# A change to a kernel

A Trainium2 kernel in raw Bass. Each change is traced through the code before it is run; then its result is given, and at the end why.

## The inputs

From the reference program:

~~~python
kernel_name = 'mk_gnn_ffn_d1_gnn_r32_d85fd0'
~~~

The reference program's inputs, by name, type and shape:

~~~text
x: float32 [625, 512]
src: int32 [10625]
dst: int32 [10625]
edge_type_8: int32 [10625]
L0_gnn_W_self: float32 [512, 512]
L0_gnn_b_self: float32 [512]
L0_gnn_W_rel: float32 [16, 512, 512]
L0_gnn_b_rel: float32 [16, 512]
L0_ffn_router_w: float32 [16, 512]
L0_ffn_gate_w: float32 [16, 512, 1024]
L0_ffn_up_w: float32 [16, 512, 1024]
L0_ffn_down_w: float32 [16, 1024, 512]
~~~

## The kernel

This version passes the check below. Parts that the changes do not touch are left out, as marked.

~~~python
from contextlib import ExitStack
import concourse.bass as bass
from concourse import mybir
F32 = mybir.dt.float32
F32R = mybir.dt.float32r
F16 = mybir.dt.float16
I32 = mybir.dt.int32
U32 = mybir.dt.uint32
ALU = mybir.AluOpType
ACT = mybir.ActivationFunctionType
AX = mybir.AxisListType
P = 128
N, D = 625, 512
TP, T = 125, 5
KC = D // P
R = 8
E = 10625
EP, EC = 125, 85
# ... lines 19 to 22 left out
IN_DIR = [sum(T * c for d, _, _, c in SPANS if d == way) for way in range(2)]
# ... lines 24 to 26 left out
HOT, HOT_SETS = 5, 3
LISTS = ((1, 5.5), (18, 2.5))
# ... lines 29 to 34 left out
NX, F = 16, 1024
SLOTS = T * P
FC = F // P
MAXOV = (2 * N - NX) // P
TILES = NX + MAXOV
LISTED = TILES + 1
FIXED = 1
AHEAD = 8
GROUPS = NX + FIXED
MAIN = 112
LN_EPS = 1e-5
def build(nc, x, src, dst, edge_type, w_self, b_self, w_rel, b_rel, router_w, gate_w, up_w, down_w, out):
    ctx = ExitStack()
    with ctx:
        def sb(name, shape, dt, c=ctx):
            return c.enter_context(nc.sbuf_tensor(name, shape, dt))
        def ps(name, shape, dt, c):
            return c.enter_context(nc.psum_tensor(name, shape, dt))
# ... lines 53 to 59 stand in the diff
        xn_whole = sb("xn_whole", [P, T, D], F32)
        xn = xn_whole[0:TP]
        logits = sb("logits", [TP, T, NX], F32)
# ... lines 63 to 66 left out
        before = sb("before", [TP, TP], F16)
        ones16 = sb("ones16", [TP, TP], F16)
        slot_iota = sb("slot_iota", [TP, P], F16)
# ... lines 70 to 75 stand in the diff
        x_loaded, edge_loaded, small_loaded = sem("x_loaded"), sem("edge_loaded"), sem("small_loaded")
        first_w_loaded, carry_loaded, xt_ready = sem("first_w_loaded"), sem("carry_loaded"), sem("xt_ready")
        bias_loaded, bias_hi, bias_ready = sem("bias_loaded"), sem("bias_hi"), sem("bias_ready")
        var_ready, root_ready, scale_ready, ln_ready = sem("var_ready"), sem("root_ready"), sem("scale_ready"), sem("ln_ready")
        tr_full, tr_hi = sem("tr_full"), sem("tr_hi")
        hot_ready, totals_full, totals_ready = sem("hot_ready"), sem("totals_full"), sem("totals_ready")
        ranks_full, ranks_taken, counts_full = sem("ranks_full"), sem("ranks_taken"), sem("counts_full")
        gathered = [sem(f"gathered{i}") for i in range(ROWS)]
        steps = sem("steps")
# ... lines 85 to 96 left out
        spare_cleared = sem("spare_cleared")
        ln2_stored, gap_ready, exp_ready = sem("ln2_stored"), sem("gap_ready"), sem("exp_ready")
        mask_ready, rank_full, places_ready = sem("mask_ready"), sem("rank_full"), sem("places_ready")
        slots_full, slots_ready, list_ready = sem("slots_full"), sem("slots_ready"), sem("list_ready")
# ... lines 101 to 106 left out
        token_rows_ready, rows_seen, tokens_loaded = sem("token_rows_ready"), sem("rows_seen"), sem("tokens_loaded")
        xt_full, xt_hi_ready, xt_lo_ready = sem("xt_full"), sem("xt_hi_ready"), sem("xt_lo_ready")
        silu_ready, hid_ready = sem("silu_ready"), sem("hid_ready")
        ht_full, ht_hi_ready, ht_lo_ready = sem("ht_full"), sem("ht_hi_ready"), sem("ht_lo_ready")
        y_copied, y_added, all_added = sem("y_copied"), sem("y_added"), sem("all_added")
# ... lines 112 to 117 stand in the diff
            instruction.then_inc(chain[name], 1)
            engine.wait_ge(chain[name], steps_done[name])
        with ExitStack() as g:
# ... lines 121 to 142 left out
            with ExitStack() as f:
# ... lines 144 to 153 left out
                shift = sb("shift", [TP, T], F32, f)
# ... lines 155 to 157 left out
                totals = sb("totals", [EC, BUCKETS], F16, f)
# ... lines 159 to 165 stand in the diff
                p_ranks = ps("p_ranks", [P, 3, 512], F32, f)
# ... lines 167 to 175 left out
                def _(sp):
# ... lines 177 to 186 left out
                    for t in range(T):
                        sp.dma_start(carry[:, t], b_self.rearrange("(a d) -> a d", a=1).to_broadcast([TP, D])).then_inc(carry_loaded, 16)
                    sp.dma_start(router_t[:], router_w.rearrange("(c p) e -> p c e", p=P)).then_inc(small_loaded, 16)
# ... lines 190 to 199 stand in the diff
                @block.gpsimd
                def _(pool):
                    q = nc.gpsimd
                    q.memset(bias_f[:], 0.0).then_inc(edge_consts, 1)
                    q.iota(iota_i[:], [[1, P]], base=0, channel_multiplier=0).then_inc(consts_ready, 1)
# ... lines 205 to 227 left out
                    q.tensor_copy(seg_iota[:], iota_i[:, 1:1 + TP])
# ... lines 229 to 234 stand in the diff
                    q.tensor_copy(tile_iota[:], iota_i[0:1, 0:LISTED])
# ... lines 236 to 294 left out
                    def ranks(k):
                        d, n, past = PARTS_OF[k]
                        dve.wait_ge(ranks_full, k + 1)
                        into = rank_part[:] if k == 2 else place_in[:, d]
                        v.tensor_reduce(into, p_ranks[0:EP, 0:past - n, 0:T * EC].rearrange("p n (b c) -> p c n b", b=T),
                                        AX.XY, ALU.max).then_inc(ranks_taken, 1)
# ... lines 301 to 367 left out
                    def ranks(k):
                        _, n, past = PARTS_OF[k]
                        if k:
                            pe.wait_ge(ranks_taken, k)
                        for s in range(n, past):
                            in_span = bucket_hot[:, T * s:T * (s + 1)].rearrange("p b c -> p (b c)")
                            m.matmul(p_ranks[0:EP, s - n, 0:T * EC], before[:], in_span, start=True, stop=False)
                            m.matmul(p_ranks[0:EP, s - n, 0:T * EC], big16[:], in_span, start=False, stop=False)
                            for b in range(T):
                                i = m.matmul(p_ranks[0:EP, s - n, b * EC:(b + 1) * EC],
                                             totals[:, T * s + b:T * s + b + 1].to_broadcast([EC, EP]), before[0:EC, 0:EC],
                                             start=False, stop=(b == T - 1))
                        i.then_inc(ranks_full, 1)
# ... lines 381 to 680 left out
        with ExitStack() as g:
            stage = {"g": stage_gate[:], "u": sb("stage_up", [P, KC, F], F32, g)[:],
                     "d": sb("stage_down", [P, FC, D], F32, g)[:]}
# ... lines 684 to 690 stand in the diff
            share = sb("share", [P, LISTED], F32, g)
            xs_hi = sb("xs_hi", [P, KC, P], F32R, g)
            xs_lo = sb("xs_lo", [P, KC, P], F32R, g)
            silu = sb("silu", [P, F], F32, g)
            hid = sb("hid", [P, F], F32, g)
            gate_ahead = sb("gate_ahead", [P, 2 * F], F32, g)
# ... lines 697 to 701 left out
            picked = sb("picked", [TP, 2, T, NX], F32, g)
            rest_whole = sb("rest_whole", [P, T, NX], F32, g)
            rest = rest_whole[0:TP]
            spare = rest_whole[:].rearrange("p t e -> p (t e)")
# ... lines 706 to 730 stand in the diff
            tile_column = sb("tile_column", [1, LISTED], I32, g)
            later_tiles = sb("later_tiles", [1, 1], I32, g)
# ... lines 733 to 735 left out
            def half(ap, k, i):
# ... lines 737 to 744 left out
            with ExitStack() as f:
                p_gate = ps("p_gate", [P, F], F32, f)
                p_up = ps("p_up", [P, F], F32, f)
                p_ht = ps("p_ht", [P, F], F32, f)
# ... lines 749 to 756 stand in the diff
                    def load(k, e, i):
                        sp.dma_start(half(stage[k], k, i), w_piece(k, e, i)).then_inc(loaded[k][i], 16)
# ... lines 759 to 765 stand in the diff
                        for i in range(2):
                            sp.wait_ge(split_lo[k], 2 * e - 1 + i)
                            load(k, expert, i)
# ... lines 769 to 776 stand in the diff
                    for part in (slice(0, MAIN), slice(MAIN, TP)):
# ... lines 778 to 783 stand in the diff
                            sp.wait_ge(split_lo[k], 2 * e - 1 + i)
                            sp.sem_inc(split_seen, 1)
# ... lines 786 to 797 left out
                        reload_or_keep("u", e + 2)
# ... lines 799 to 804 stand in the diff
                        next_tiles(e)
# ... lines 806 to 808 left out
                    expert = listed(AHEAD + 1)
# ... lines 810 to 821 left out
                def _(pool):
                    q = nc.gpsimd
                    def gather(e):
                        pool.wait_ge(token_rows_ready, e)
# ... lines 826 to 846 stand in the diff
                    pool.sem_inc(all_added, 1)
                @block.vector
                def _(dve):
                    v = nc.vector
                    v.memset(mask[:, T], 0.0)
                    def low(k, e, i):
# ... lines 853 to 860 stand in the diff
                        dve.wait_ge(done["u"], e + 1)
                        for i in range(2):
                            dve.wait_ge(silu_ready, 2 * e + i + 1)
                            v.tensor_tensor(hid[:, i * 512:(i + 1) * 512], silu[:, i * 512:(i + 1) * 512], p_up[:, i * 512:(i + 1) * 512],
                                            ALU.mult).then_inc(hid_ready, 1)
                    def h_low(e):
                        for i in range(2):
                            dve.wait_ge(ht_hi_ready, 2 * e + i + 1)
# ... lines 869 to 874 stand in the diff
                    for c in range(2):
                        src_logits = logits[:] if c == 0 else rest
                        link("dve", dve, v.tensor_reduce(best[:, c], src_logits, AX.X, ALU.max))
                        link("dve", dve, v.tensor_tensor(cand[:], src_logits, wide(best[:, c]), ALU.not_equal))
                        link("dve", dve, v.scalar_tensor_tensor(cand[:], cand[:], float(NX), iota, ALU.mult, ALU.add))
# ... lines 880 to 957 stand in the diff
                        x_low(e)
# ... lines 959 to 962 left out
                    def body(e, nth):
# ... lines 964 to 967 left out
                        next_inputs(e + 1)
# ... lines 969 to 985 stand in the diff
# ... lines 986 to 993 left out
                def _(act):
                    s = nc.scalar
                    def high(k, e, i, past=False):
                        if is_ahead(k, e):
                            act.wait_ge(ahead_loaded[i], 16)
                        elif k == "g" and past:
                            act.wait_ge(loaded[k][i], 16 * e)
                        else:
                            act.wait_ge(loaded[k][i], 16 * e + 16)
                        s.copy(half(w_hi[k][:], k, i), staged(k, e, i)).then_inc(split_hi[k], 1)
# ... lines 1004 to 1016 stand in the diff
                        if not (isinstance(e, int) and e == 0):
                            act.wait_ge(hid_ready, 2 * e)
                        for i in range(2):
                            s.activation(silu[:, i * 512:(i + 1) * 512], p_gate[:, i * 512:(i + 1) * 512], ACT.Silu).then_inc(silu_ready, 1)
# ... lines 1021 to 1024 left out
                    def y_copy(e, first):
                        column = listed(tile_column, e, T * NX - 1)
# ... lines 1027 to 1029 left out
                        s.copy(rows_of_out[:], slot_rows[:, 1, bass.ds(column, 1)])
# ... lines 1031 to 1054 stand in the diff
                        high("u", e, 1)
                    def body(e, nth, past=False):
                        h_high(e - 1)
                        if nth != 1:
                            y_copy(e - 2, nth == 2)
                            high("d", e - 1, 0)
# ... lines 1061 to 1066 stand in the diff
                    high("d", 0, 1)
# ... lines 1068 to 1073 stand in the diff
                    body(AHEAD - 1, None)
# ... lines 1075 to 1085 left out
                    y_copy(n - 1, False)
# ... lines 1087 to 1111 stand in the diff
                                                 start=(c == 0 and x_part is xs_hi and w_part is w_hi),
                                                 stop=(c == KC - 1 and x_part is xs_lo))
                        i.then_inc(done[k], 1)
                    def turn_tokens(e):
                        pe.wait_ge(tokens_loaded, 16 * e)
# ... lines 1117 to 1125 left out
                    def down(e, first, last=False):
# ... lines 1127 to 1130 left out
                        for c in range(FC):
# ... lines 1132 to 1134 left out
                            m.matmul(p_y[:], hs_hi[:, c], hi[:, c], start=(c == 0), stop=False)
# ... lines 1136 to 1158 stand in the diff
                    with pe.Fori(2, n - 1) as e:
# ... lines 1160 to 1182 left out
~~~

## The check

Each version is built for the chip and then run in the instruction-level simulator with its race detector on. The run must end, and the outputs must be finite and agree with the reference within bounds. A version can fail by a data race, a semaphore race, a deadlock, NaN or inf, wrong values, a read of memory that it has not written, or a refusal by the build. The simulator fills memory that was never written with NaN and refuses most reads of bytes that still belong to an earlier tile.

## Change 1, to the kernel above

~~~diff
--- before.py
+++ after.py
@@ -53,7 +53,8 @@
         def sem(name):
             return ctx.enter_context(nc.semaphore(name))
         h_dram = nc.dram_tensor("h_dram", [1 + 2 * R * N, D], F32).ap()
-        token_dram = nc.dram_tensor("token_dram", [N + 1, D + NX], F32).ap()
+        token_dram = nc.dram_tensor("token_dram", [N + 1, D], F32).ap()
+        share_dram = nc.dram_tensor("share_dram", [N + 1, NX], F32).ap()
         ident = sb("ident", [P, P], F32)
         ones = sb("ones", [P, P], F32)
         x2 = sb("x2", [TP, T, D], F32)
@@ -70,6 +71,7 @@
         expert_iota = sb("expert_iota", [TP, NX], F32)
         tile_iota = sb("tile_iota", [1, LISTED], F32)
         token_id = sb("token_id", [TP, T], F32)
+        token_id16 = sb("token_id16", [TP, T], F16)
         spare_row = sb("spare_row", [P, 1], F32)
         chain = {e: sem(f"{e}_chain") for e in ("dve", "act", "pool")}
         consts_ready, edge_consts = sem("consts_ready"), sem("edge_consts")
@@ -112,6 +114,10 @@
         x2_stored, out_rows_ready = sem("x2_stored"), sem("out_rows_ready")
         shares_ready, shares_stored = sem("shares_ready"), sem("shares_stored")
         first_hot_ready, first_shares_full = sem("first_hot_ready"), sem("first_shares_full")
+        early_mask_ready, early_rank_full, second_hot_ready = sem("early_mask_ready"), sem("early_rank_full"), sem("second_hot_ready")
+        second_rows_full, rank_ready = sem("second_rows_full"), sem("rank_ready")
+        groups_ready, list_counted = sem("groups_ready"), sem("list_counted")
+        second_share_loaded, shares_loaded = sem("second_share_loaded"), sem("shares_loaded")
         steps_done = {"dve": 0, "act": 0, "pool": 0}
         def link(name, engine, instruction):
             steps_done[name] += 1
@@ -159,7 +165,7 @@
                 crow = sb("crow", [1, BUCKETS], F32, f)
                 per_block = sb("per_block", [1, 2, BUCKETS], F32, f)
                 bias_f = sb("bias_f", [P, D], F32, f)
-                zero_rows = sb("zero_rows", [P, D + NX], F32, f)
+                zero_rows = sb("zero_rows", [P, D], F32, f)
                 token_id_i = sb("token_id_i", [TP, T], I32, f)
                 spare_row_i = sb("spare_row_i", [P, 1], I32, f)
                 p_t = ps("p_t", [P, 2, 512], F32, f)
@@ -190,10 +196,11 @@
                     sp.wait_ge(route_consts, 1)
                     sp.dma_start(out[N:N + P, :], zero_rows[:, 0:D]).then_inc(spare_cleared, 16)
                     sp.dma_start(token_dram[0:1, :], zero_rows[0:1]).then_inc(spare_cleared, 16)
+                    sp.dma_start(share_dram[0:1, :], zero_rows[0:1, 0:NX]).then_inc(spare_cleared, 16)
                     sp.dma_start(h_dram[0:1, :], zero_rows[0:1, 0:D]).then_inc(spare_cleared, 16)
                     for i in range(2):
                         sp.dma_start(stage_gate[:, 2 * i:2 * i + 2], gate_w[0][i]).then_inc(loaded["g"][i], 16)
-                    sp.wait_ge(spare_cleared, 48)
+                    sp.wait_ge(spare_cleared, 64)
                     sp.wait_ge(small_loaded, 16)
                     sp.wait_ge(carry_loaded, 16 * T)
                     sp.wait_ge(first_w_loaded, 16)
@@ -229,6 +236,7 @@
                     q.iota(token_id_i[:], [[TP, T]], base=1, channel_multiplier=1)
                     link("pool", pool, q.iota(spare_row_i[:], [[0, 1]], base=N + 1, channel_multiplier=1))
                     q.tensor_copy(token_id[:], token_id_i[:])
+                    q.tensor_copy(token_id16[:], token_id_i[:])
                     q.tensor_copy(spare_row[:], spare_row_i[:])
                     q.tensor_copy(expert_iota[:], iota_i[0:TP, 0:NX])
                     q.tensor_copy(slot_iota[:], iota_i[0:TP, 0:P])
@@ -684,7 +692,10 @@
             shape = {"g": [P, KC, F], "u": [P, KC, F], "d": [P, FC, D]}
             w_hi = {k: sb(f"{k}_hi_sb", shape[k], F32R, g) for k in "gud"}
             w_lo = {k: sb(f"{k}_lo_sb", shape[k], F32R, g) for k in "gud"}
-            tokens = sb("tokens", [P, D + NX], F32, g)
+            tokens = sb("tokens", [P, D], F32, g)
+            share_rows = sb("share_rows", [P, NX], F32, g)
+            second_share_rows = sb("second_share_rows", [P, NX], F32, g)
+            rows_of_second = sb("rows_of_second", [P, 1], I32, g)
             slot_rows = sb("slot_rows", [P, 2, T * NX], F32, g)
             rows_of_tokens = sb("rows_of_tokens", [P, 1], I32, g)
             rows_of_out = sb("rows_of_out", [P, 1], I32, g)
@@ -706,25 +717,31 @@
             cand = sb("cand", [TP, T, NX], F32, g)
             hot = sb("hot", [TP, 2, T, NX], F32, g)
             mask = sb("mask", [TP, T + 1, NX], F16, g)
-            slot_hot = silu[0:TP].bitcast(F16)[:, 0:2 * T * P].rearrange("p (c n) -> p c n", c=2 * T)
+            slot_hot = gate_ahead[0:TP, 960:1600].bitcast(F16).rearrange("p (c n) -> p c n", c=2 * T)
             named = sb("named", [TP, 2, T, NX], F32, g)
             tag = sb("tag", [TP, 2 * T, T, NX], F16, g)
             best = sb("best", [TP, 2, T], F32, g)
             choice = sb("choice", [TP, 2, T], F32, g)
             rank = sb("rank", [TP, T + 1, NX], F32, g)
-            shares = picked
+            shares = gate_ahead[0:TP, 1760:1920].rearrange("p (c t e) -> p c t e", c=2, t=T)
             place = sb("place", [TP, 2, T], F32, g)
             nth_tile = sb("nth_tile", [TP, 2, T], F32, g)
             step = sb("step", [TP, 2, T], F32, g)
-            first_place = sb("first_place", [TP, T], F32, g)
+            above = gate_ahead[0:TP, 1600:1760].rearrange("p (c t e) -> p c t e", c=2, t=T)
+            n_above = sb("n_above", [TP, 2, T], F32, g)
+            early_mask = sb("early_mask", [TP, 2, T], F16, g)
+            early_place = sb("early_place", [TP, 2, T], F32, g)
+            more = sb("more", [TP, NX], F32, g)
+            in_nth = sb("in_nth", [TP, T, 2 * T], F32, g)
             first_hot = gate_ahead[0:TP, 0:T * P].rearrange("p (t n) -> p t n", t=T)
+            second_hot = gate_ahead[0:TP, T * P:2 * T * P].bitcast(F16)[:, 0:T * P].rearrange("p (t n) -> p t n", t=T)
             weight = sb("weight", [TP, 2, T], F32, g)
             gap = sb("gap", [TP, T], F32, g)
             idle = sb("idle", [TP, T], F32, g)
             extra = sb("extra", [TP, NX], F32, g)
             in_group = sb("in_group", [TP, GROUPS], F32, g)
             upto = sb("upto", [TP, 2, GROUPS], F32, g)
-            le = hid[0:1, 0:2 * LISTED * GROUPS].rearrange("p (a i g) -> p a i g", a=2, i=LISTED)
+            le = xn_whole[0:1].rearrange("p t d -> p (t d)")[:, 0:2 * LISTED * GROUPS].rearrange("p (a i g) -> p a i g", a=2, i=LISTED)
             list_f = sb("list_f", [1, 4, LISTED], F32, g)
             tile_kept = sb("tile_kept", [1, LISTED], I32, g)
             tile_expert = sb("tile_expert", [1, LISTED], I32, g)
@@ -749,8 +766,11 @@
                 p_x = ps("p_x", [P, 512], F32, f)
                 p_y = ps("p_y", [P, 512], F32, f)
                 p_rank = p_ht[0:TP, 0:(T + 1) * NX].rearrange("p (t e) -> p t e", t=T + 1)
-                p_slots = p_ht[:, 512:512 + T * NX]
+                p_slots = p_y[:, 2 * NX:2 * NX + T * NX]
                 p_shares = p_y[:, 0:1]
+                p_early = p_y[0:TP, 0:2 * T].rearrange("p (e t) -> p e t", e=2)
+                p_second_rows = p_ht[:, 640:641]
+                p_first = [a[:, 0:2 * P] for a in (p_x, p_y)]
                 block = f.enter_context(nc.Block())
                 @block.sync
                 def _(sp):
@@ -759,7 +779,7 @@
                     token_rows = token_dram[1:N + 1].rearrange("(t p) d -> p t d", p=TP)
                     out_rows = out[0:N].rearrange("(t p) d -> p t d", p=TP)
                     for part in (slice(0, MAIN), slice(MAIN, TP)):
-                        sp.dma_start(token_rows[part, :, 0:D], xn[part]).then_inc(ln2_stored, 16)
+                        sp.dma_start(token_rows[part], xn[part]).then_inc(ln2_stored, 16)
                     load("u", 0, 0)
                     load("u", 0, 1)
                     def reload(k, e, expert):
@@ -769,8 +789,6 @@
                     def listed(e):
                         return sp.value_load(tile_expert[0:1, bass.ds(e, 1)], min_val=0, max_val=NX - 1)
                     reload("g", 1, 1)
-                    sp.wait_ge(shares_ready, 1)
-                    sp.dma_start(token_rows[:, :, D:D + NX], shares[:, 0]).then_inc(shares_stored, 16)
                     load("d", 0, 0)
                     load("d", 0, 1)
                     reload("u", 1, 1)
@@ -778,6 +796,8 @@
                         sp.dma_start(out_rows[part], x2[part]).then_inc(x2_stored, 16)
                     sp.wait_ge(list_ready, 1)
                     n = sp.value_load(later_tiles[:], min_val=0, max_val=MAXOV) + NX
+                    sp.wait_ge(shares_ready, 1)
+                    sp.dma_start(share_dram[1:N + 1].rearrange("(t p) e -> p t e", p=TP), shares[:, 0]).then_inc(shares_stored, 16)
                     def reload_or_keep(k, e):
                         expert, kept = listed(e), sp.value_load(tile_kept[0:1, bass.ds(e, 1)], min_val=0, max_val=1)
                         for i in range(2):
@@ -799,6 +819,7 @@
                     expert = listed(AHEAD)
                     sp.wait_ge(ln2_stored, 32)
                     sp.wait_ge(first_shares_full, 1)
+                    sp.wait_ge(shares_stored, 16)
                     for i in range(2):
                         sp.dma_start(ahead[i], w_piece("g", expert, i)).then_inc(ahead_loaded[i], 16)
                     with sp.Fori(2, AHEAD - 2) as e:
@@ -826,21 +847,95 @@
                         pool.sem_inc(rows_seen, 1)
                         q.indirect_dma_start(tokens[:], None, token_dram, bass.IndirectOffsetOnAxis(ap=rows_of_tokens[:].bitcast(U32), axis=0)
                                              ).then_inc(tokens_loaded, 16)
+                    def gather_shares(e):
+                        q.indirect_dma_start(share_rows[:], None, share_dram, bass.IndirectOffsetOnAxis(ap=rows_of_tokens[:].bitcast(U32), axis=0)
+                                             ).then_inc(shares_loaded, 16)
                     def add_rows(e):
                         pool.wait_ge(y_copied, e + 1)
                         pool.sem_inc(rows_seen, 1)
                         q.indirect_dma_start(out, bass.IndirectOffsetOnAxis(ap=rows_of_out[:].bitcast(U32), axis=0), y_sb[:], None,
                                              compute_op=ALU.add).then_inc(y_added, 16)
+                    iota = expert_iota[:].unsqueeze(1).to_broadcast([TP, T, NX])
+                    def wide(a):
+                        return a.unsqueeze(2).to_broadcast([TP, T, NX])
+                    pool.wait_ge(mask_ready, 1)
+                    q.tensor_tensor(gap[:], best[:, 1], best[:, 0], ALU.subtract).then_inc(gap_ready, 1)
+                    for c in range(2):
+                        q.tensor_tensor(named[:, c], hot[:, c], wide(token_id[:]), ALU.mult)
                     pool.wait_ge(ln2_stored, 32)
+                    pool.wait_ge(token_rows_ready, 1)
+                    pool.sem_inc(rows_seen, 1)
+                    q.indirect_dma_start(tokens[:], None, token_dram, bass.IndirectOffsetOnAxis(ap=rows_of_second[:].bitcast(U32), axis=0)
+                                         ).then_inc(tokens_loaded, 16)
+                    pool.wait_ge(rank_ready, 1)
+                    n_tok, n_extra, cum = rank[:, T], extra[:], upto
+                    q.memset(in_group[:, 0:FIXED], 1.0)
+                    link("pool", pool, q.tensor_scalar(n_extra, n_tok, float(P), None, ALU.is_gt))
+                    for k in range(2, T):
+                        link("pool", pool, q.tensor_scalar(more[:], n_tok, float(k * P), None, ALU.is_gt))
+                        link("pool", pool, q.tensor_tensor(n_extra, n_extra, more[:], ALU.add))
+                    q.tensor_scalar(in_group[:, FIXED:NX], n_extra[:, FIXED:NX], 1.0, None, ALU.add)
+                    link("pool", pool, q.tensor_copy(in_group[:, NX:GROUPS], n_extra[:, 0:FIXED]))
+                    link("pool", pool, q.tensor_copy(cum[:, 0], in_group[:]))
+                    shifts = (1, 2, 4, 8, 16)
+                    for k, shift in enumerate(shifts):
+                        a, b = cum[:, k % 2], cum[:, (k + 1) % 2]
+                        q.tensor_copy(b[:, 0:shift], a[:, 0:shift])
+                        link("pool", pool, q.tensor_tensor(b[:, shift:GROUPS], a[:, shift:GROUPS], a[:, 0:GROUPS - shift], ALU.add))
+                    pool.sem_inc(groups_ready, 1)
+                    end = cum[:, len(shifts) % 2]
+                    group, begin, within, beyond = [list_f[:, k] for k in range(4)]
+                    for c in range(2):
+                        i = q.tensor_tensor(picked[:, c], hot[:, c], rank[:, 0:T], ALU.mult)
+                    link("pool", pool, i)
+                    for half in (8, 4, 2):
+                        link("pool", pool, q.tensor_tensor(picked[:, :, :, 0:half], picked[:, :, :, 0:half], picked[:, :, :, half:2 * half], ALU.add))
+                    link("pool", pool, q.tensor_tensor(place[:], picked[:, :, :, 0], picked[:, :, :, 1], ALU.add))
+                    link("pool", pool, q.tensor_scalar(nth_tile[:], place[:], float(P), None, ALU.is_ge))
+                    for k in range(2, T):
+                        link("pool", pool, q.tensor_scalar(step[:], place[:], float(k * P), None, ALU.is_ge))
+                        link("pool", pool, q.tensor_tensor(nth_tile[:], nth_tile[:], step[:], ALU.add))
+                    link("pool", pool, q.tensor_scalar(step[:], nth_tile[:], -float(P), None, ALU.mult))
+                    link("pool", pool, q.tensor_tensor(step[:], step[:], place[:], ALU.add))
+                    nths, names = nth_tile[:].rearrange("p c t -> p (c t)"), named[:].rearrange("p c t e -> p (c t) e")
+                    steps = step[:].rearrange("p c t -> p (c t)")
+                    for c in range(2 * T):
+                        q.tensor_scalar(slot_hot[:, c], slot_iota[:], steps[:, c:c + 1], None, ALU.is_equal)
+                    for j in range(T):
+                        link("pool", pool, q.tensor_scalar(in_nth[:, j], nths, float(j), None, ALU.is_equal))
+                        i = q.tensor_tensor(tag[:, :, j], in_nth[:, j].unsqueeze(2).to_broadcast([TP, 2 * T, NX]), names, ALU.mult)
+                    i.then_inc(places_ready, 1)
+                    pool.wait_ge(list_counted, 1)
+                    q.tensor_scalar(beyond, group, float(NX), None, ALU.is_ge)
+                    link("pool", pool, q.tensor_tensor(within, tile_iota[:], begin, ALU.subtract))
+                    q.tensor_scalar(tile_kept[:], within, 0.0, None, ALU.is_gt)
+                    link("pool", pool, q.tensor_scalar(begin, beyond, -float(NX), None, ALU.mult))
+                    link("pool", pool, q.tensor_tensor(group, group, begin, ALU.add))
+                    link("pool", pool, q.tensor_tensor(within, within, beyond, ALU.add))
+                    link("pool", pool, q.tensor_scalar(within, within, float(T - 1), None, ALU.min))
+                    q.tensor_copy(tile_expert[:], group)
+                    link("pool", pool, q.tensor_scalar(within, within, float(NX), None, ALU.mult))
+                    link("pool", pool, q.tensor_tensor(begin, within, group, ALU.add))
+                    q.tensor_copy(tile_column[:], begin)
+                    q.tensor_scalar(later_tiles[:], end[0:1, GROUPS - 1:GROUPS], float(NX), None, ALU.subtract).then_inc(list_ready, 1)
+                    pool.wait_ge(slots_ready, 1)
+                    link("pool", pool, q.tensor_scalar(spare[:], slot_rows[:, 0], 0.0, spare_row[:, 0:1], ALU.is_equal, ALU.mult))
+                    link("pool", pool, q.tensor_scalar(slot_rows[:, 1], slot_rows[:, 0], -1.0, None, ALU.add))
+                    q.tensor_tensor(slot_rows[:, 1], slot_rows[:, 1], spare[:], ALU.add).then_inc(out_rows_ready, 1)
+                    gather(2)
                     pool.wait_ge(shares_stored, 16)
-                    for e in range(1, 4):
-                        gather(e)
+                    q.indirect_dma_start(second_share_rows[:], None, share_dram, bass.IndirectOffsetOnAxis(ap=rows_of_second[:].bitcast(U32), axis=0)
+                                         ).then_inc(second_share_loaded, 16)
+                    gather_shares(2)
+                    gather(3)
+                    gather_shares(3)
+                    pool.wait_ge(list_ready, 1)
                     pool.wait_ge(x2_stored, 32)
-                    pool.wait_ge(list_ready, 1)
                     n = pool.value_load(later_tiles[:], min_val=0, max_val=MAXOV) + NX
                     with pool.Fori(4, n) as e:
                         add_rows(e - 4)
                         gather(e)
+                        gather_shares(e)
                     for k in range(4, 0, -1):
                         add_rows(n - k)
                     pool.wait_ge(y_added, 16 * n)
@@ -853,8 +948,12 @@
                         dve.wait_ge(split_hi[k], 2 * e + i + 1)
                         v.tensor_tensor(half(w_lo[k][:], k, i), staged(k, e, i), half(w_hi[k][:], k, i).bitcast(F32),
                                         ALU.subtract).then_inc(split_lo[k], 1)
+                    def first_x_low(h):
+                        dve.wait_ge(xt_hi_ready, h + 1)
+                        v.tensor_tensor(xs_lo[:, 2 * h:2 * h + 2].rearrange("p c n -> p (c n)"), p_first[h],
+                                        xs_hi[:, 2 * h:2 * h + 2].rearrange("p c n -> p (c n)").bitcast(F32), ALU.subtract).then_inc(xt_lo_ready, 1)
                     def x_low(e):
-                        dve.wait_ge(xt_hi_ready, e + 1)
+                        dve.wait_ge(xt_hi_ready, e + 2)
                         v.tensor_tensor(xs_lo[:].rearrange("p c n -> p (c n)"), p_x[:], xs_hi[:].rearrange("p c n -> p (c n)").bitcast(F32),
                                         ALU.subtract).then_inc(xt_lo_ready, 1)
                     def hidden(e):
@@ -869,6 +968,24 @@
                             v.tensor_tensor(hs_lo[:, 4 * i:4 * i + 4].rearrange("p c n -> p (c n)"), p_ht[:, i * 512:(i + 1) * 512],
                                             hs_hi[:, 4 * i:4 * i + 4].rearrange("p c n -> p (c n)").bitcast(F32),
                                             ALU.subtract).then_inc(ht_lo_ready, 1)
+                    first_two = logits[:, :, 0:2].rearrange("p t e -> p e t")
+                    link("dve", dve, v.tensor_tensor(above, logits[:].unsqueeze(1).to_broadcast([TP, 2, T, NX]),
+                                                     first_two.unsqueeze(3).to_broadcast([TP, 2, T, NX]), ALU.is_gt))
+                    link("dve", dve, v.tensor_tensor(above[:, 1, :, 0], logits[:, :, 0], logits[:, :, 1], ALU.is_ge))
+                    link("dve", dve, v.tensor_reduce(n_above[:], above, AX.X, ALU.add))
+                    v.tensor_scalar(early_mask[:], n_above[:], 2.0, None, ALU.is_lt).then_inc(early_mask_ready, 1)
+                    dve.wait_ge(early_rank_full, 1)
+                    dve.wait_ge(early_mask_ready, 1)
+                    link("dve", dve, v.scalar_tensor_tensor(early_place[:], p_early, 1.0, early_mask[:], ALU.add, ALU.mult))
+                    for t in range(T):
+                        i = v.tensor_scalar(first_hot[:, t], slot_iota[:], 1.0, early_place[:, 0, t:t + 1], ALU.add, ALU.is_equal)
+                    i.then_inc(first_hot_ready, 1)
+                    for t in range(T):
+                        i = v.tensor_scalar(second_hot[:, t], slot_iota[:], 1.0, early_place[:, 1, t:t + 1], ALU.add, ALU.is_equal)
+                    i.then_inc(second_hot_ready, 1)
+                    low("g", 0, 0)
+                    first_x_low(0)
+                    low("g", 0, 1)
                     iota = expert_iota[:].unsqueeze(1).to_broadcast([TP, T, NX])
                     def wide(a):
                         return a.unsqueeze(2).to_broadcast([TP, T, NX])
@@ -880,78 +997,11 @@
                         link("dve", dve, v.tensor_reduce(choice[:, c], cand[:], AX.X, ALU.min))
                         link("dve", dve, v.tensor_tensor(hot[:, c], iota, wide(choice[:, c]), ALU.is_equal))
                         if c == 0:
+                            first_x_low(1)
                             link("dve", dve, v.scalar_tensor_tensor(rest, hot[:, 0], -3.0e38, logits[:], ALU.mult, ALU.add))
                     v.tensor_tensor(mask[:, 0:T], hot[:, 0], hot[:, 1], ALU.add).then_inc(mask_ready, 1)
-                    v.tensor_tensor(gap[:], best[:, 1], best[:, 0], ALU.subtract).then_inc(gap_ready, 1)
-                    for c in range(2):
-                        v.tensor_tensor(named[:, c], hot[:, c], wide(token_id[:]), ALU.mult)
-                    dve.wait_ge(rank_full, 1)
-                    link("dve", dve, v.tensor_copy(rank[:], p_rank))
-                    dve.wait_ge(mask_ready, 1)
-                    link("dve", dve, v.scalar_tensor_tensor(first_place[:], rank[:, 0:T, 0], 1.0, mask[:, 0:T, 0], ALU.add, ALU.mult))
-                    for t in range(T):
-                        i = v.tensor_scalar(first_hot[:, t], slot_iota[:], 1.0, first_place[:, t:t + 1], ALU.add, ALU.is_equal)
-                    i.then_inc(first_hot_ready, 1)
-                    low("g", 0, 0)
-                    for c in range(2):
-                        i = v.tensor_tensor(picked[:, c], hot[:, c], rank[:, 0:T], ALU.mult)
-                    link("dve", dve, i)
-                    link("dve", dve, v.tensor_reduce(place[:], picked[:], AX.X, ALU.add))
-                    link("dve", dve, v.tensor_scalar(nth_tile[:], place[:], float(P), None, ALU.is_ge))
-                    for k in range(2, T):
-                        link("dve", dve, v.scalar_tensor_tensor(nth_tile[:], place[:], float(k * P), nth_tile[:], ALU.is_ge, ALU.add))
-                    link("dve", dve, v.scalar_tensor_tensor(step[:], nth_tile[:], -float(P), place[:], ALU.mult, ALU.add))
-                    nths, names = nth_tile[:].rearrange("p c t -> p (c t)"), named[:].rearrange("p c t e -> p (c t) e")
-                    steps = step[:].rearrange("p c t -> p (c t)")
-                    for c in range(2 * T):
-                        v.tensor_scalar(slot_hot[:, c], slot_iota[:], steps[:, c:c + 1], None, ALU.is_equal)
-                    for j in range(T):
-                        i = v.scalar_tensor_tensor(tag[:, :, j], nths.unsqueeze(2).to_broadcast([TP, 2 * T, NX]), float(j), names,
-                                                   ALU.is_equal, ALU.mult)
-                    i.then_inc(places_ready, 1)
-                    x_low(0)
-                    low("g", 0, 1)
-                    dve.wait_ge(exp_ready, 1)
-                    link("dve", dve, v.tensor_scalar(best[:, 0], gap[:], 1.0, None, ALU.add))
-                    link("dve", dve, v.reciprocal(weight[:, 0], best[:, 0]))
-                    link("dve", dve, v.tensor_tensor(weight[:, 1], weight[:, 0], gap[:], ALU.mult))
-                    for c in range(2):
-                        i = v.tensor_tensor(shares[:, c], hot[:, c], wide(weight[:, c]), ALU.mult)
-                    link("dve", dve, i)
-                    v.tensor_tensor(shares[:, 0], shares[:, 0], shares[:, 1], ALU.add).then_inc(shares_ready, 1)
                     low("u", 0, 0)
                     low("u", 0, 1)
-                    n_tok, n_extra, cum = rank[:, T], extra[:], upto
-                    v.memset(in_group[:, 0:FIXED], 1.0)
-                    link("dve", dve, v.tensor_scalar(n_extra, n_tok, float(P), None, ALU.is_gt))
-                    for k in range(2, T):
-                        link("dve", dve, v.scalar_tensor_tensor(n_extra, n_tok, float(k * P), n_extra, ALU.is_gt, ALU.add))
-                    v.tensor_scalar(in_group[:, FIXED:NX], n_extra[:, FIXED:NX], 1.0, None, ALU.add)
-                    link("dve", dve, v.tensor_copy(in_group[:, NX:GROUPS], n_extra[:, 0:FIXED]))
-                    link("dve", dve, v.tensor_copy(cum[:, 0], in_group[:]))
-                    shifts = (1, 2, 4, 8, 16)
-                    for k, shift in enumerate(shifts):
-                        a, b = cum[:, k % 2], cum[:, (k + 1) % 2]
-                        v.tensor_copy(b[:, 0:shift], a[:, 0:shift])
-                        link("dve", dve, v.tensor_tensor(b[:, shift:GROUPS], a[:, shift:GROUPS], a[:, 0:GROUPS - shift], ALU.add))
-                    end = cum[:, len(shifts) % 2]
-                    ends = end[0:1].unsqueeze(1).to_broadcast([1, LISTED, GROUPS])
-                    nth = tile_iota[:].unsqueeze(2).to_broadcast([1, LISTED, GROUPS])
-                    group, begin, within, beyond = [list_f[:, k] for k in range(4)]
-                    link("dve", dve, v.tensor_tensor(le[:, 0], ends, nth, ALU.is_le))
-                    link("dve", dve, v.tensor_tensor(le[:, 1], le[:, 0], ends, ALU.mult))
-                    v.tensor_reduce(group, le[:, 0], AX.X, ALU.add)
-                    link("dve", dve, v.tensor_reduce(begin, le[:, 1], AX.X, ALU.max))
-                    v.tensor_scalar(beyond, group, float(NX), None, ALU.is_ge)
-                    link("dve", dve, v.tensor_tensor(within, tile_iota[:], begin, ALU.subtract))
-                    v.tensor_scalar(tile_kept[:], within, 0.0, None, ALU.is_gt)
-                    link("dve", dve, v.scalar_tensor_tensor(group, beyond, -float(NX), group, ALU.mult, ALU.add))
-                    link("dve", dve, v.tensor_tensor(within, within, beyond, ALU.add))
-                    link("dve", dve, v.tensor_scalar(within, within, float(T - 1), None, ALU.min))
-                    v.tensor_copy(tile_expert[:], group)
-                    v.scalar_tensor_tensor(tile_column[:], within, float(NX), group, ALU.mult, ALU.add)
-                    v.tensor_scalar(later_tiles[:], end[0:1, GROUPS - 1:GROUPS], float(NX), None, ALU.subtract).then_inc(list_ready, 1)
-                    dve.wait_ge(list_ready, 1)
                     def next_inputs(e):
                         low("g", e, 0)
                         low("g", e, 1)
@@ -969,17 +1019,35 @@
                         hidden(e)
                         low("u", e + 1, 0)
                         low("u", e + 1, 1)
-                    n = dve.value_load(later_tiles[:], min_val=0, max_val=MAXOV) + NX
-                    next_inputs(1)
+                    low("g", 1, 0)
+                    low("g", 1, 1)
                     hidden(0)
+                    x_low(1)
+                    dve.wait_ge(groups_ready, 1)
+                    cum = upto
+                    end = cum[:, len(range(5)) % 2]
+                    ends = end[0:1].unsqueeze(1).to_broadcast([1, LISTED, GROUPS])
+                    nth = tile_iota[:].unsqueeze(2).to_broadcast([1, LISTED, GROUPS])
+                    group, begin, within, beyond = [list_f[:, k] for k in range(4)]
+                    link("dve", dve, v.tensor_tensor(le[:, 0], ends, nth, ALU.is_le))
+                    link("dve", dve, v.tensor_tensor(le[:, 1], le[:, 0], ends, ALU.mult))
+                    v.tensor_reduce(group, le[:, 0], AX.X, ALU.add)
+                    v.tensor_reduce(begin, le[:, 1], AX.X, ALU.max).then_inc(list_counted, 1)
+                    dve.wait_ge(exp_ready, 1)
+                    link("dve", dve, v.tensor_scalar(best[:, 0], gap[:], 1.0, None, ALU.add))
+                    link("dve", dve, v.reciprocal(weight[:, 0], best[:, 0]))
+                    link("dve", dve, v.tensor_tensor(weight[:, 1], weight[:, 0], gap[:], ALU.mult))
+                    for c in range(2):
+                        i = v.tensor_tensor(shares[:, c], hot[:, c], wide(weight[:, c]), ALU.mult)
+                    link("dve", dve, i)
+                    v.tensor_tensor(shares[:, 0], shares[:, 0], shares[:, 1], ALU.add).then_inc(shares_ready, 1)
                     low("u", 1, 0)
                     low("u", 1, 1)
                     low("d", 0, 0)
                     low("d", 0, 1)
-                    dve.wait_ge(slots_ready, 1)
-                    link("dve", dve, v.tensor_scalar(spare[:], slot_rows[:, 0], 0.0, spare_row[:, 0:1], ALU.is_equal, ALU.mult))
-                    v.scalar_tensor_tensor(slot_rows[:, 1], slot_rows[:, 0], -1.0, spare[:], ALU.add, ALU.add).then_inc(out_rows_ready, 1)
                     body(1, 1)
+                    dve.wait_ge(list_ready, 1)
+                    n = dve.value_load(later_tiles[:], min_val=0, max_val=MAXOV) + NX
                     with dve.Fori(2, AHEAD - 1) as e:
                         body(e, None)
                     body(AHEAD - 1, None)
@@ -1004,13 +1072,17 @@
                     def listed(a, e, most):
                         return e if isinstance(e, int) and e <= FIXED else act.value_load(a[0:1, bass.ds(e, 1)], min_val=0, max_val=most)
                     def x_high(e):
-                        act.wait_ge(xt_full, e + 1)
-                        if isinstance(e, int) and e == 0:
+                        act.wait_ge(xt_full, e + 2)
+                        if isinstance(e, int) and e == 1:
                             s.copy(xs_hi[:].rearrange("p c n -> p (c n)"), p_x[:]).then_inc(xt_hi_ready, 1)
                             return
-                        expert, column = listed(tile_expert, e, NX - 1), listed(tile_column, e + 1, T * NX - 1)
-                        s.copy(share[:, bass.ds(e, 1)], tokens[:, bass.ds(expert + D, 1)])
+                        expert = listed(tile_expert, e, NX - 1)
                         s.copy(xs_hi[:].rearrange("p c n -> p (c n)"), p_x[:]).then_inc(xt_hi_ready, 1)
+                        act.wait_ge(shares_loaded, 16 * e - 16)
+                        s.copy(share[:, bass.ds(e, 1)], share_rows[:, bass.ds(expert, 1)])
+                        next_rows(e)
+                    def next_rows(e):
+                        column = listed(tile_column, e + 1, T * NX - 1)
                         s.copy(rows_of_tokens[:], slot_rows[:, 0, bass.ds(column, 1)]).then_inc(token_rows_ready, 1)
                     def silus(e):
                         act.wait_ge(done["g"], e + 1)
@@ -1031,24 +1103,24 @@
                         s.activation(y_sb[:], p_y[:], ACT.Copy, scale=share[:, bass.ds(e, 1)]).then_inc(y_copied, 1)
                     high("g", 0, 0)
                     high("g", 0, 1)
+                    for h in range(2):
+                        act.wait_ge(xt_full, h + 1)
+                        s.copy(xs_hi[:, 2 * h:2 * h + 2].rearrange("p c n -> p (c n)"), p_first[h]).then_inc(xt_hi_ready, 1)
+                    act.wait_ge(second_rows_full, 1)
+                    s.copy(rows_of_second[:], p_second_rows).then_inc(token_rows_ready, 1)
+                    high("u", 0, 0)
+                    act.wait_ge(rank_full, 1)
+                    s.copy(rank[:], p_rank).then_inc(rank_ready, 1)
+                    high("u", 0, 1)
                     act.wait_ge(gap_ready, 1)
                     s.activation(gap[:], gap[:], ACT.Exp).then_inc(exp_ready, 1)
                     act.wait_ge(exp_ready, 1)
                     s.activation(idle[:], gap[:], ACT.Silu)
-                    x_high(0)
-                    high("u", 0, 0)
-                    high("u", 0, 1)
-                    act.wait_ge(slots_full, 1)
-                    s.copy(rows_of_tokens[:], p_slots[:, 1:2]).then_inc(token_rows_ready, 1)
-                    s.copy(slot_rows[:, 0], p_slots).then_inc(slots_ready, 1)
-                    act.wait_ge(slots_ready, 1)
                     def next_inputs(e, past=False):
                         act.wait_ge(done["g"], e)
                         high("g", e, 0, past)
                         high("g", e, 1, past)
                         silus(e - 1)
-                        if isinstance(e, int) and e == 1:
-                            act.wait_ge(list_ready, 1)
                         x_high(e)
                         act.wait_ge(done["u"], e)
                         high("u", e, 0)
@@ -1061,6 +1133,11 @@
                             high("d", e - 1, 1)
                         next_inputs(e + 1, past)
                     next_inputs(1)
+                    act.wait_ge(slots_full, 1)
+                    s.copy(slot_rows[:, 0], p_slots).then_inc(slots_ready, 1)
+                    act.wait_ge(slots_ready, 1)
+                    act.wait_ge(list_ready, 1)
+                    next_rows(1)
                     act.wait_ge(first_shares_full, 1)
                     s.copy(share[:, 0:1], p_shares)
                     high("d", 0, 0)
@@ -1068,6 +1145,8 @@
                     n = act.value_load(later_tiles[:], min_val=0, max_val=MAXOV) + NX
                     body(1, 1)
                     act.wait_ge(out_rows_ready, 1)
+                    act.wait_ge(second_share_loaded, 16)
+                    s.copy(share[:, 1:2], second_share_rows[:, 1:2])
                     body(2, 2)
                     with act.Fori(3, AHEAD - 1) as e:
                         body(e, None)
@@ -1087,25 +1166,36 @@
                 @block.tensor
                 def _(pe):
                     m = nc.tensor
-                    pe.wait_ge(mask_ready, 1)
-                    m.matmul(p_rank, before[:], mask[:], start=True, stop=False)
-                    for k in range(1, T + 1):
-                        i = m.matmul(p_rank[:, k:T + 1], ones16[:], mask[:, 0:T + 1 - k], start=False, stop=(k == T))
-                    i.then_inc(rank_full, 1)
+                    pe.wait_ge(early_mask_ready, 1)
+                    m.matmul(p_y[0:TP, 0:2 * T], before[:], early_mask[:].rearrange("p e t -> p (e t)"), start=True, stop=False)
+                    for k in range(1, T):
+                        i = m.matmul(p_early[:, :, k:T], ones16[:], early_mask[:, :, 0:T - k], start=False, stop=(k == T - 1))
+                    i.then_inc(early_rank_full, 1)
                     pe.wait_ge(first_hot_ready, 1)
                     for c in range(KC):
                         for t in range(T):
-                            i = m.matmul(p_x[:, c * P:(c + 1) * P], xn[:, t, c * P:(c + 1) * P], first_hot[:, t],
+                            i = m.matmul(p_first[c // 2][:, c % 2 * P:(c % 2 + 1) * P], xn[:, t, c * P:(c + 1) * P], first_hot[:, t],
                                          start=(t == 0), stop=(t == T - 1))
-                    i.then_inc(xt_full, 1)
-                    pe.wait_ge(places_ready, 1)
-                    for c in range(2 * T):
-                        i = m.matmul(p_slots, slot_hot[:, c], tag[:, c].rearrange("p j e -> p (j e)"), start=(c == 0), stop=(c == 2 * T - 1))
-                    i.then_inc(slots_full, 1)
+                        if c % 2:
+                            i.then_inc(xt_full, 1)
+                    pe.wait_ge(second_hot_ready, 1)
+                    for t in range(T):
+                        i = m.matmul(p_second_rows, second_hot[:, t], token_id16[:, t:t + 1], start=(t == 0), stop=(t == T - 1))
+                    i.then_inc(second_rows_full, 1)
+                    def ranks():
+                        pe.wait_ge(mask_ready, 1)
+                        m.matmul(p_rank, before[:], mask[:], start=True, stop=False)
+                        for k in range(1, T + 1):
+                            i = m.matmul(p_rank[:, k:T + 1], ones16[:], mask[:, 0:T + 1 - k], start=False, stop=(k == T))
+                        i.then_inc(rank_full, 1)
                     def wide_product(k, e, into):
                         for c in range(KC):
                             if c % 2 == 0:
                                 pe.wait_ge(split_lo[k], 2 * e + c // 2 + 1)
+                                if k == "g" and isinstance(e, int) and e == 0:
+                                    pe.wait_ge(xt_lo_ready, c // 2 + 1)
+                                    if c:
+                                        ranks()
                             for x_part, w_part in ((xs_hi, w_hi), (xs_hi, w_lo), (xs_lo, w_hi)):
                                 for h in range(2):
                                     i = m.matmul(into[:, h * 512:(h + 1) * 512], x_part[:, c], w_part[k][:, c, h * 512:(h + 1) * 512],
@@ -1136,23 +1226,30 @@
                             m.matmul(p_y[:], hs_hi[:, c], lo[:, c], start=False, stop=False)
                             i = m.matmul(p_y[:], hs_lo[:, c], hi[:, c], start=False, stop=(c == FC - 1))
                         i.then_inc(done["d"], 1)
+                    def first_shares():
+                        pe.wait_ge(shares_ready, 1)
+                        pe.wait_ge(slots_ready, 1)
+                        for t in range(T):
+                            i = m.matmul(p_shares, first_hot[:, t], shares[:, 0, t, 0:1], start=(t == 0), stop=(t == T - 1))
+                        i.then_inc(first_shares_full, 1)
                     def body(e, nth, last):
                         turn_hidden(e - 1)
                         pe.wait_ge(silu_ready, 2 * e)
-                        pe.wait_ge(xt_lo_ready, e + 1)
+                        pe.wait_ge(xt_lo_ready, e + 2)
                         wide_product("g", e, p_gate)
+                        if nth == 1:
+                            first_shares()
                         wide_product("u", e, p_up)
                         if not last:
                             turn_tokens(e + 1)
                         down(e - 1, nth == 1)
-                    pe.wait_ge(xt_lo_ready, 1)
                     wide_product("g", 0, p_gate)
                     wide_product("u", 0, p_up)
                     turn_tokens(1)
-                    pe.wait_ge(shares_ready, 1)
-                    for t in range(T):
-                        i = m.matmul(p_shares, first_hot[:, t], shares[:, 0, t, 0:1], start=(t == 0), stop=(t == T - 1))
-                    i.then_inc(first_shares_full, 1)
+                    pe.wait_ge(places_ready, 1)
+                    for c in range(2 * T):
+                        i = m.matmul(p_slots, slot_hot[:, c], tag[:, c].rearrange("p j e -> p (j e)"), start=(c == 0), stop=(c == 2 * T - 1))
+                    i.then_inc(slots_full, 1)
                     body(1, 1, False)
                     pe.wait_ge(list_ready, 1)
                     n = pe.value_load(later_tiles[:], min_val=0, max_val=MAXOV) + NX
~~~

### Trace

1. Hunks in order:
- `token_dram` narrows to D, `share_dram` is new.
- `token_id16` and nine semaphores are new.
- `zero_rows` narrows; a fourth zero store, wait 48→64.
- Pool fills `token_id16`.
- `tokens` narrows; `share_rows`, `second_share_rows`, `rows_of_second` are new.
- `slot_hot`, `above`, `shares`, `second_hot` go into `gate_ahead`; `le` goes into `xn_whole`; small tiles are added.
- `p_slots` moves to `p_y`; `p_early`, `p_second_rows`, `p_first` are new.
- SP: the share store comes after `list_ready`; the ahead load adds `shares_stored`.
- Pool takes over gap, named, ranking, list and spare work, plus share gathers.
- DVE: early top-two test, split first x, shortened routing.
- ACT: `xt_full` counts shift by one, `next_rows` is split out.
- PE: early rank, halves of x, second rows, `ranks()` inside the first gate product, later slots and shares.

2. Overlays of `gate_ahead` (2048 fp32). `first_hot` is 0:640. `second_hot` takes 640 f16 from column 640, so 640:960. `slot_hot` 960:1600 bitcasts to 1280 f16 = 10*128. `above` 1600:1760 and `shares` 1760:1920 hold 2*5*16 = 160 each. None overlap. Does the ahead DMA overwrite live data? SP waits `first_shares_full` and `shares_stored` 16. PE reads `second_hot` and `slot_hot` earlier in its program than `first_shares`, and matmuls complete in order; DVE finished `above` before `early_mask_ready`. Closed.

3. `le`: MAXOV = 1234//128 = 9, LISTED = 26, GROUPS = 17, so 884 of 2560 columns on partition 0. Readers of `xn` are the ln2 DMAs and the first-token matmuls. DVE waits `groups_ready`, which Pool raises after `ln2_stored` 32. DVE's `first_x_low(1)` follows `xt_hi_ready` 2, which follows `xt_full` 2 after c=3. Both readers are finished.

4. Early test: `above[c,t,e]` is logits e > logits c; entry (1, 0) becomes `is_ge`, so a tie between experts 0 and 1 favours 0, like the MIN choice. Fewer than two above means selected. The rank matmuls add ones16 over earlier t. `(rank+1)*mask` equals slot+1 only for selected tokens. Ids up to 625 are exact in F16. Unfilled slots give row 0, which is zeroed.

5. PSUM `p_y`: PE writes `p_early`; DVE reads it under a link before `first_hot_ready`; PE then writes `p_first[1]` at c=2,3. ACT and DVE read that before `xt_lo_ready` 2, which the first gate product awaits at c=2. `p_slots` columns 32:112 come later. ACT reads them, `slots_ready`; `first_shares` waits for it before writing column 0. ACT copies `p_shares` before `high("d",0,0)`, and `down(0)` needs that split. Is the bank safe against `down`? The left-out wait in `down` is not visible, but the split of d comes through ACT's FIFO after the copy. `p_ht`: rank is in bank 0, column 640 in bank 1; `turn_hidden(0)` follows hidden(0), after silus(0), after both ACT reads.

6. Counts. `xt_full`: 1, 2 for the halves, 3 for `turn_tokens(1)`; `x_high(1)` waits 3, `x_low(1)` waits `xt_hi_ready` 3, body(1) waits `xt_lo_ready` 3. At e=2 all are 4. `xs_hi` is rewritten only after `xt_full`, issued after the up product. `token_rows_ready`: 1 from `rows_of_second`, 2 from `next_rows(1)`, 3 from `next_rows(2)`; gather(e) waits e. `shares_loaded`: x_high(2) waits 16, e=4 waits 48, general 16(e-1); gather_shares starts at 2, so these match. `rows_of_tokens` is rewritten in `next_rows(e)` after both gathers of e are complete. `tokens` is overwritten by gather(2) only after ACT saw `xt_full` 3. `rows_seen` keeps one per token gather and add. `spare_cleared`: four stores, 64.

7. Does the first pass stall? DVE: early work, low g, halves, mask, low u 0, low g 1, hidden(0), x_low(1), `groups_ready`. Pool needs `rank_ready` for that: ACT after `rank_full`, PE at c=2 of gate 0, needing `mask_ready` and split_lo g 2, both already produced by DVE. `xt_full` 3 needs `tokens_loaded` 16: Pool issues that gather before `rank_ready`. ACT then waits `slots_full`: PE waits `places_ready`, which Pool raises before `list_counted`. Then `list_ready`, `next_rows(1)`, `first_shares_full`. PE reaches the latter after `turn_hidden(0)` and gate 1; DVE posts `shares_ready` without needing PE beyond tile 0. SP reaches the share store after `list_ready`. x_high(2) needs gather_shares(2), after `shares_stored`. No cycle.

8. Pool arithmetic. Halving 8, 4, 2 then 0+1 sums 16 columns. The threshold loops link each step. Scan end is index 5%2 = 1 on both engines. In the list, `within` reads `begin` before `begin` is reused; `tile_column` is within*16+group. Unlinked writes such as `beyond` or `b[:, 0:shift]` precede a linked instruction, whose wait covers them too. The Trainium skill warns of reads of a different core's partitions; every Pool operand starts at partition 0 and maps lane to lane. No Pool operand is in PSUM: `rank` is copied by ACT first.

9. `spare` overlays `rest_whole`: DVE's last read precedes `mask_ready`, which Pool awaited. `best[:,0]` is overwritten by DVE after `exp_ready`, behind Pool's `gap_ready`. `share[:,1:2]` is copied before body(2,2); its first use is y_copy(1) in body(3). `half` and `steps` are rebound only inside Pool's function, which calls neither outer name.

10. Space grows by about half a KiB; the total cannot be formed. Left-out `zero_rows` fills are not visible.

11. No fault was found. The riskiest access is `le` over `xn_whole` while ln2 DMAs read it, closed by `pool.wait_ge(ln2_stored, 32)` ahead of `pool.sem_inc(groups_ready, 1)`. The forecast is a pass.

Verdict before the run: it passes the check (chance of passing: 80 in 100).

### Result

The version passed the check. It also gave the right result on a Trainium2 chip.

## Why change 1 passed

A near version failed with a data race:

~~~text
RaceCondition: Single-core race (core 0)
READ(mask) without proper synchronization with prior op WRITE(mask) which is Pool instruction #233, but this READ is only synchronized with Pool instructions through #232.
Prior Instruction I-7161 :  PL Memset out=[dt.float16@mask_set+80:[[96, 125], [1, 16]]] mode=Const constant=0 
Current Instruction I-8357 :  PE Matmult wait:S[mask_ready]>=1 out=[dt.float32@p_ht_set:[[1024, 125], [1, 96]]] in=[dt.float16@mask_set:[[96, 125], [1, 96]], dt.float16@before_set:[[125, 125], [1, 125]]] start_tensor_calc=True stop_tensor_calc=False tile_size=(128, 128) tile_position=(0, 0) 
~~~

From that version to this one:

~~~diff
--- before.py
+++ after.py
@@ -767,5 +767,5 @@
                 p_y = ps("p_y", [P, 512], F32, f)
                 p_rank = p_ht[0:TP, 0:(T + 1) * NX].rearrange("p (t e) -> p t e", t=T + 1)
-                p_slots = p_ht[:, 512:512 + T * NX]
+                p_slots = p_y[:, 2 * NX:2 * NX + T * NX]
                 p_shares = p_y[:, 0:1]
                 p_early = p_y[0:TP, 0:2 * T].rearrange("p (e t) -> p e t", e=2)
@@ -856,5 +856,4 @@
                         q.indirect_dma_start(out, bass.IndirectOffsetOnAxis(ap=rows_of_out[:].bitcast(U32), axis=0), y_sb[:], None,
                                              compute_op=ALU.add).then_inc(y_added, 16)
-                    q.memset(mask[:, T], 0.0)
                     iota = expert_iota[:].unsqueeze(1).to_broadcast([TP, T, NX])
                     def wide(a):
@@ -945,4 +944,5 @@
                 def _(dve):
                     v = nc.vector
+                    v.memset(mask[:, T], 0.0)
                     def low(k, e, i):
                         dve.wait_ge(split_hi[k], 2 * e + i + 1)
@@ -1229,4 +1229,5 @@
                     def first_shares():
                         pe.wait_ge(shares_ready, 1)
+                        pe.wait_ge(slots_ready, 1)
                         for t in range(T):
                             i = m.matmul(p_shares, first_hot[:, t], shares[:, 0, t, 0:1], start=(t == 0), stop=(t == T - 1))
~~~

The race of the near version concerns column T of `mask`. `ranks()` reads the whole tile in `m.matmul(p_rank, before[:], mask[:], start=True, stop=False)`, behind only `pe.wait_ge(mask_ready, 1)`. That semaphore is raised by DVE's `v.tensor_tensor(mask[:, 0:T], ...)`, which does not write column T.

Here `v.memset(mask[:, T], 0.0)` opens the DVE block. DVE is strict FIFO, and many linked DVE instructions complete between the memset and the increment, so one wait covers both writers.

In the near version the line was `q.memset(mask[:, T], 0.0)` on Pool. The message names that pair: Pool `I-7161` writes `mask_set+80`, and PE `I-8357` waits only `S[mask_ready]>=1` and reads 96 columns. 80 is T*NX, the start of the last block. PE was synchronised with Pool only through #232; the memset is #233. The deciding rule, seen in code and message: an increment on a compute instruction covers its own engine's earlier compute, and another engine's only where its own engine has waited for that work.

The other sharp place, `le` over `xn_whole`, holds through `pool.wait_ge(ln2_stored, 32)` before `groups_ready`, and for the matmul reads through the `xt_hi_ready` wait in `first_x_low(1)`.

The trace in hindsight. The forecast was right. Steps 2, 3, 5 and 6 decide it: overlays, PSUM reuse and counts recount correctly (884 of 2560 columns, `p_slots` 32:112, `xt_full` 3 for tile 1). The trace never asked who writes `mask[:, T]`; step 7 took `mask_ready` as covering the matmul, so the place where the near version broke went untested.

Step 7 is false in "without needing PE beyond tile 0": `x_low(1)` precedes `shares_ready` on DVE and needs `xt_full` 3, from `turn_tokens(1)`. PE issues that before `first_shares`, so no cycle follows.

Steps 5 and 10 left unseen lines open: the wait in `down`, the `zero_rows` fills and the space total. The pass settles them for the checker; the chip run gave the right result.

To carry over. When a tile has two writers, such as a constant column and computed columns, and its reader or a writer moves in an engine rebalance, check that the reader's wait covers the engine of each writer.
